# Phase B, the chunked state-space convolution: two groups of channels per turn, with PSUM layout, buffer rings, semaphore counts and the final evacuation reworked to match

A Trainium2 kernel in raw Bass, reviewed for correctness before it was run.

## The reference

~~~python
import numpy as np
import jax
import jax.numpy as jnp
def _softmax(x, axis=-1):
    return jax.nn.softmax(x, axis=axis)
def _gelu(x):
    return jax.nn.gelu(x, approximate=True)
def _silu(x):
    return jax.nn.silu(x)
def _sigmoid(x):
    return jax.nn.sigmoid(x)
def _layernorm(x, axis=-1, eps=1e-05):
    m = jnp.mean(x, axis=axis, keepdims=True)
    v = jnp.var(x, axis=axis, keepdims=True)
    return (x - m) / jnp.sqrt(v + eps)
def _scatter_add(tgt, idx, src, axis=0):
    return tgt.at[idx].add(src)
def _segment_sum(src, seg, n):
    return jax.ops.segment_sum(src, seg, n)
kernel_name = 'mk_sandwich_d1_jaxref_r4_dc91ae'
def setup_inputs(seed: int=0):
    np.random.seed(seed)
    _w = jnp.asarray
    def _L0_attn_setup():
        import jax, jax.numpy as jnp
        import numpy as np
        B, L, D, S, K, FF = (2, 1024, 256, 16, 3, 672)
        EPS = 1e-06
        def rmsnorm(x, w):
            var = jnp.mean(x * x, axis=-1, keepdims=True)
            return x * jax.lax.rsqrt(var + EPS) * w
        key = jax.random.key(seed)
        ks = jax.random.split(key, 12)
        return {'u': jax.random.normal(ks[0], (B, L, D), jnp.float32), 'pre_norm_w': jnp.ones((D,), jnp.float32), 'in_proj_w': jax.random.normal(ks[1], (3 * D, D), jnp.float32) * D ** (-0.5), 'short_w': jax.random.normal(ks[2], (3 * D, 1, K), jnp.float32) * 0.3, 'short_b': jax.random.normal(ks[3], (3 * D,), jnp.float32) * 0.02, 'log_poles': -(jax.random.uniform(ks[4], (D, S, 1), jnp.float32) * 0.3 + 0.001), 'residues': jax.random.normal(ks[5], (D, S), jnp.float32) * S ** (-0.5), 'D_skip': jax.random.normal(ks[6], (D,), jnp.float32) * 0.02, 'out_proj_w': jax.random.normal(ks[7], (D, D), jnp.float32) * D ** (-0.5), 'post_norm_w': jnp.ones((D,), jnp.float32), 'l1_w': jax.random.normal(ks[8], (FF, D), jnp.float32) * D ** (-0.5), 'l2_w': jax.random.normal(ks[9], (FF, D), jnp.float32) * D ** (-0.5), 'l3_w': jax.random.normal(ks[10], (D, FF), jnp.float32) * FF ** (-0.5)}
    _L0_attn_in = _L0_attn_setup()
    def _L0_ffn_setup():
        import jax, jax.numpy as jnp
        import numpy as np
        LORA_DIM = 16
        LORA_TOKEN_INDEX = 1
        B, S, D, H = (4, 512, 256, 1024)
        key = jax.random.key(seed)
        ks = jax.random.split(key, 6)
        x = jax.random.normal(ks[0], (B, S, D), dtype=jnp.float32)
        W1 = jax.random.normal(ks[1], (H, D), dtype=jnp.float32) * 0.02
        b1 = jnp.zeros((H,), dtype=jnp.float32)
        W2 = jax.random.normal(ks[2], (D, H), dtype=jnp.float32) * 0.02
        b2 = jnp.zeros((D,), dtype=jnp.float32)
        scale = jnp.asarray(0.001, dtype=jnp.float32)
        return {'x': x, 'W1': W1, 'b1': b1, 'W2': W2, 'b2': b2, 'scale': scale}
    _L0_ffn_in = _L0_ffn_setup()
    _d = {'L0_attn_u': _L0_attn_in['u'], 'L0_attn_pre_norm_w': _L0_attn_in['pre_norm_w'], 'L0_attn_in_proj_w': _L0_attn_in['in_proj_w'], 'L0_attn_short_w': _L0_attn_in['short_w'], 'L0_attn_short_b': _L0_attn_in['short_b'], 'L0_attn_log_poles': _L0_attn_in['log_poles'], 'L0_attn_residues': _L0_attn_in['residues'], 'L0_attn_D_skip': _L0_attn_in['D_skip'], 'L0_attn_out_proj_w': _L0_attn_in['out_proj_w'], 'L0_attn_post_norm_w': _L0_attn_in['post_norm_w'], 'L0_attn_l1_w': _L0_attn_in['l1_w'], 'L0_attn_l2_w': _L0_attn_in['l2_w'], 'L0_attn_l3_w': _L0_attn_in['l3_w'], 'L0_ffn_W1': _L0_ffn_in['W1'], 'L0_ffn_b1': _L0_ffn_in['b1'], 'L0_ffn_W2': _L0_ffn_in['W2'], 'L0_ffn_b2': _L0_ffn_in['b2'], 'L0_ffn_scale': _L0_ffn_in['scale']}
    _x0 = _d['L0_attn_u']
    _d['L0_attn_u'] = jax.random.normal(jax.random.fold_in(jax.random.key(seed), 1), (2, 4096, 256), dtype=_x0.dtype)
    del _x0
    return _d
def reference(L0_attn_u, L0_attn_pre_norm_w, L0_attn_in_proj_w, L0_attn_short_w, L0_attn_short_b, L0_attn_log_poles, L0_attn_residues, L0_attn_D_skip, L0_attn_out_proj_w, L0_attn_post_norm_w, L0_attn_l1_w, L0_attn_l2_w, L0_attn_l3_w, L0_ffn_W1, L0_ffn_b1, L0_ffn_W2, L0_ffn_b2, L0_ffn_scale):
    def _L0_attn_ref(u, pre_norm_w, in_proj_w, short_w, short_b, log_poles, residues, D_skip, out_proj_w, post_norm_w, l1_w, l2_w, l3_w):
        import jax, jax.numpy as jnp
        import numpy as np
        B, L, D, S, K, FF = (2, 1024, 256, 16, 3, 672)
        EPS = 1e-06
        def rmsnorm(x, w):
            var = jnp.mean(x * x, axis=-1, keepdims=True)
            return x * jax.lax.rsqrt(var + EPS) * w
        Lc = u.shape[1]
        z = rmsnorm(u, pre_norm_w) @ in_proj_w.T
        zc = z.transpose(0, 2, 1)
        z_pre = jax.lax.conv_general_dilated(zc, short_w, window_strides=(1,), padding=[(K - 1, 0)], dimension_numbers=('NCH', 'OIH', 'NCH'), feature_group_count=3 * D)
        z_pre = z_pre + short_b[None, :, None]
        x2, x1, v = jnp.split(z_pre, 3, axis=1)
        t = jnp.arange(Lc, dtype=jnp.float32)
        h = jnp.sum(residues[:, :, None] * jnp.exp(log_poles * t[None, None, :]), axis=1)
        xv = x1 * v
        n = 2 * Lc
        Xf = jnp.fft.rfft(xv, n=n)
        Hf = jnp.fft.rfft(h, n=n)
        yconv = jnp.fft.irfft(Xf * Hf[None], n=n)[..., :Lc]
        y = (yconv + xv * D_skip[None, :, None]) * x2
        y = y.transpose(0, 2, 1)
        y = y @ out_proj_w.T + u
        zm = rmsnorm(y, post_norm_w)
        mlp = jax.nn.gelu(zm @ l1_w.T) * (zm @ l2_w.T) @ l3_w.T
        return y + mlp
    def _L0_ffn_ref(x, W1, b1, W2, b2, scale):
        import jax, jax.numpy as jnp
        import numpy as np
        LORA_DIM = 16
        LORA_TOKEN_INDEX = 1
        B, S, D, H = (4, 512, 256, 1024)
        Bx, Sx, Dx = x.shape
        Hx = W1.shape[0]
        lt = jax.lax.dynamic_slice_in_dim(x, LORA_TOKEN_INDEX, LORA_DIM, axis=1)
        even = lt[:, ::2, :]
        odd = lt[:, 1::2, :]
        m1 = (even[:, :4, :, None] * odd[:, :4, None, :]).reshape(Bx, Hx, Dx)
        m2 = (even[:, 4:, :, None] * odd[:, 4:, None, :]).reshape(Bx, Dx, Hx)
        h = jnp.einsum('bsd,hd->bsh', x, W1) + scale * jnp.einsum('bsd,bhd->bsh', x, m1) + b1
        h = jax.nn.gelu(h, approximate=False)
        out = jnp.einsum('bsh,oh->bso', h, W2) + scale * jnp.einsum('bsh,boh->bso', h, m2) + b2
        return out
    x = L0_attn_u
    x = x + _layernorm(_L0_attn_ref(_layernorm(x, axis=-1), L0_attn_pre_norm_w, L0_attn_in_proj_w, L0_attn_short_w, L0_attn_short_b, L0_attn_log_poles, L0_attn_residues, L0_attn_D_skip, L0_attn_out_proj_w, L0_attn_post_norm_w, L0_attn_l1_w, L0_attn_l2_w, L0_attn_l3_w), axis=-1)
    x = x + _layernorm(_L0_ffn_ref(_layernorm(x, axis=-1), L0_ffn_W1, L0_ffn_b1, L0_ffn_W2, L0_ffn_b2, L0_ffn_scale), axis=-1)
    return x
_drawn_inputs = setup_inputs
def setup_inputs(seed=0):
    import zlib
    import numpy as np
    out = dict(_drawn_inputs(seed))
    spreads = {'L0_attn_pre_norm_w': (1.0, 0.2),
     'L0_attn_post_norm_w': (1.0, 0.2),
     'L0_ffn_b1': (0.0, 0.1),
     'L0_ffn_b2': (0.0, 0.1)}
    factors = {'L0_attn_short_b': 3.536, 'L0_attn_D_skip': 33.006}
    for name, (base, spread) in spreads.items():
        noise = np.random.default_rng([zlib.crc32(name.encode()), seed]).standard_normal(out[name].shape)
        drawn = base * np.exp(spread * noise) if base else spread * noise
        out[name] = jnp.asarray(drawn.astype(out[name].dtype))
    for name, factor in factors.items():
        out[name] = (out[name] * factor).astype(out[name].dtype)
    return out
~~~

## The kernel before

This version passed the check below.

Parts that the change does not touch are left out, as marked.

~~~python
from contextlib import ExitStack
import concourse.bass as bass
from concourse import mybir
ALU = mybir.AluOpType
ACT = mybir.ActivationFunctionType
F32 = mybir.dt.float32
F32R = mybir.dt.float32r
P = 128
B, L, D = 2, 4096, 256
TOKENS = B * L
KB = D // P
STATES = 16
TAPS = 3
ZB = 3 * D // P
CH = P
COLS = TOKENS // CH
BC = L // CH
FF = 672
FULL, REST = FF // P, FF % P
FB = FULL + 1
H = 1024
HB = H // P
EPS_LN, EPS_RMS = 1e-5, 1e-6
TA = 512
CA = TA // P
UA = TOKENS // TA
GC = P // STATES
GROUPS = D // GC
BCONSTS = 12
FIRST = GROUPS // 2
QUAD = 4
TOEPS_EARLY = 2
TC = 256
CC = TC // P
UC = TOKENS // TC
UCB = UC // B
LORA = 4
# ... lines 38 to 45 left out
def toeplitz_rows(taps_dram, g):
    return bass.AP(taps_dram.tensor, 2 * CH * GC * g, [[1, P], [2 * CH, GC], [1, CH]])
def toep_early(v, g):
    return v["wl3"][g][:].rearrange("p m o -> p (m o)")[:, 0:GC * CH].rearrange("p (c t) -> p c t", t=CH).bitcast(F32)
def build(nc, x, pre_w, in_w, short_w, short_b, lp_chan, lp_group, lp_flat, res_chan, res_group,
          d_skip, out_w, post_w, l1_w, l2_w, l3_w, w1, b1, w2, b2, scale, out):
    x2_dram = nc.dram_tensor("x2_scratch", (P, KB, TOKENS), F32, kind="Internal").ap()
    taps_dram = nc.dram_tensor("taps_scratch", (D, 2 * CH), F32, kind="Internal").ap()
    toep_dram = nc.dram_tensor("toep_scratch", (GROUPS - TOEPS_EARLY, P, GC, CH), F32, kind="Internal").ap()
    lora_dram = nc.dram_tensor("lora_scratch", (4 * LORA, D), F32, kind="Internal").ap()
    with ExitStack() as whole:
        def sb(ctx, name, shape, dt=F32):
            return ctx.enter_context(nc.sbuf_tensor(name, shape, dt))
        def ps(ctx, name, shape):
            return ctx.enter_context(nc.psum_tensor(name, shape, F32))
        def sem(ctx, name):
            return ctx.enter_context(nc.semaphore(name))
# ... lines 63 to 98 left out
def phase_a(nc, whole, sb, ps, sem, v):
# ... lines 100 to 102 left out
    POWERS = 16
    FIRST_POWERS, LAST_POWERS = 18, 3
    ROWS_HERE = 2
    OVER, SLOTS, XBUFS = TAPS - 1, 4, 3
    ORDER = (2, 4, 3, 5, 0, 1)
    NORMED = {2: (0,), 4: (1,), 5: (2, 3)}
    with ExitStack() as ctx:
# ... lines 110 to 147 left out
        S = {n: sem(ctx, "a_" + n) for n in names.split()}
        CHAIN = 9
# ... lines 150 to 176 left out
        def _(sp):
# ... lines 178 to 190 left out
            for u in range(UA):
                if u + XBUFS + 1 < UA:
                    load_rows(u + XBUFS + 1)
                if u == 2:
                    sp.dma_start(v["lpg"][:], v["lp_group"]).then_inc(v["poles_in"], 16)
                    sp.dma_start(v["rg"][:], v["res_group"]).then_inc(v["poles_in"], 16)
                    sp.dma_start(v["lpb_first"][:], bass.AP(v["lp_flat"].tensor, 0, [[0, P], [1, FIRST * P]])
                                 ).then_inc(v["poles_in"], 16)
                if u == LAST_POWERS + 3:
                    sp.wait_ge(S["taps_out"], 16)
                    for g in range(TOEPS_EARLY):
                        sp.dma_start(toep_early(v, g), toeplitz_rows(taps_dram, g)).then_inc(v["toep_early_in"], 16)
                if u > LAST_POWERS + 2:
                    for g in matrices_at(u):
# ... lines 205 to 215 left out
        def _(pool):
            nc.gpsimd.iota(back[:], [[-1, CH]], base=CH - 1, channel_multiplier=0,
                           allow_small_or_imprecise_dtypes=True).then_inc(S["consts"], 1)
            nc.gpsimd.memset(neg_half[:], -0.5).then_inc(S["consts"], 1)
            nc.gpsimd.memset(zero[:], 0.0).then_inc(S["consts"], 1)
            nc.gpsimd.memset(v["neg_one"][:], -1.0).then_inc(S["consts"], 1)
            nc.gpsimd.memset(ident[:], 1.0).then_inc(S["consts"], 1)
            pool.wait_ge(S["consts"], 5)
            nc.gpsimd.affine_select(ident[:], ident[:], [[-1, P]], ALU.is_equal, 0.0, base=0,
                                    channel_multiplier=1).then_inc(S["consts"], 1)
            def scan_consts():
                own, own_high, later = v["own"], v["own_high"], v["later"]
                nc.gpsimd.iota(v["to_end"][:], [[0, 1]], base=CH - 1, channel_multiplier=-1,
                               allow_small_or_imprecise_dtypes=True).then_inc(v["bconst"], 1)
                nc.gpsimd.iota(v["ahead"][:], [[-1, CH]], base=CH, channel_multiplier=0,
                               allow_small_or_imprecise_dtypes=True).then_inc(v["bconst"], 1)
                nc.gpsimd.memset(own[:], 1.0).then_inc(v["bconst"], 1)
                nc.gpsimd.memset(own_high[:], 1.0).then_inc(v["bconst"], 1)
                nc.gpsimd.memset(later[:], 1.0).then_inc(v["bconst"], 1)
                pool.wait_ge(v["bconst"], 5)
                nc.gpsimd.memset(later[:, :, :, 0:1], 0.0).then_inc(v["bconst"], 1)
                pair_rows, rows = 2 * STATES, [t[:].rearrange("p a (k b) j -> p a k (b j)", k=KB)
                                               for t in (own, own_high)]
# ... lines 239 to 248 left out
                pool.wait_ge(v["bconst"], 11)
                nc.gpsimd.memset(own[:, :, :, BC - 1:], 0.0).then_inc(v["bconst"], 1)
            def row_scales(u):
                cols = slice(u * CA, (u + 1) * CA)
# ... lines 253 to 314 left out
        def _(act):
# ... lines 316 to 320 left out
            act.wait_ge(lpc_in, 16)
            def powers(steps):
                for i in steps:
                    wait(act, S["tap_sum"], i - POWERS + 1)
                    s, kb = divmod(i, KB)
                    nc.scalar.activation(pole_pow[:, i % POWERS], back[:], ACT.Exp,
                                         scale=lpc[:, kb, s:s + 1]).then_inc(S["tap_exp"], 1)
            def norm_rows(u, chunks):
                act.wait_ge(x_in[u % XBUFS], 16 * (u // XBUFS + 1))
# ... lines 330 to 336 left out
            def turned_high(u, b):
                act.wait_ge(S["zt_done"], KB * u + b + 1)
                wait(act, S["z_mm"], ZB * (u - 1))
                nc.scalar.activation(zt[0][:, u % 2, b], ps_t[b][:], ACT.Copy).then_inc(S["zh_done"], 1)
            def first_tap(u, i):
                m, b = ORDER[i], ZB * u + i
# ... lines 343 to 356 left out
            def gate_rows(u, j):
                act.wait_ge(S["xt_done"], KB * u + j + 1)
                nc.scalar.activation(seq[:, :, j, u * CA:(u + 1) * CA],
                                     ps_x[j][:].rearrange("p c h -> p h c"), ACT.Copy).then_inc(S["xs_done"], 1)
            powers(powers_at(None)[:8])
            act.wait_ge(pre_in, 16)
# ... lines 363 to 372 left out
            for n in range(UA + 2):
# ... lines 374 to 384 left out
                if n == LAST_POWERS + 3:
                    act.wait_ge(v["poles_in"], 48)
                    act.wait_ge(v["bconst"], 2)
                    nc.scalar.activation(v["collect_first"][:], v["lpb_first"][:, 0:QUAD * P], ACT.Exp,
                                         scale=v["to_end"][:, 0:1]).then_inc(v["collect_early"], 1)
        @block.vector
        def _(dve):
# ... lines 392 to 406 left out
            def skip_tap():
                dve.wait_ge(S["tap_sum"], KB * STATES)
                for k in range(KB):
                    nc.vector.tensor_tensor(taps[:, k, CH - 1:CH], taps[:, k, CH - 1:CH],
# ... lines 411 to 444 left out
            for n in range(UA + 2):
                for i in range(ZB):
# ... lines 447 to 458 left out
                    if valid(n, UA) and i != 4:
                        dve.wait_ge(S["mid_done"], (ZB - 1) * n + (i if i < 4 else 4) + 1)
                        add_tap(n, i, 2, "conv_done")
                    if i in (0, 3):
                        long_taps(powers_at(n, i))
                if n == LAST_POWERS:
                    skip_tap()
        @block.tensor
        def _(pe):
            pe.wait_ge(S["consts"], 6)
            def turn_rows(u, b):
# ... lines 470 to 473 left out
                for c in range(CA):
                    mm = nc.tensor.transpose(ps_t[b][:, c * P:(c + 1) * P], zn[:, u % 2, c, b * P:(b + 1) * P], ident[:])
                mm.then_inc(S["zt_done"], 1)
            def turn_gated(u, j):
                pe.wait_ge(S["xv_done"], KB * u + j + 1)
                wait(pe, S["xs_done"], KB * (u - 1) + j + 1)
                for c in range(CA):
                    mm = nc.tensor.transpose(ps_x[j][:, c], xv[:, j, c * P:(c + 1) * P], ident[:])
                mm.then_inc(S["xt_done"], 1)
            def project(u, i):
                m, b = ORDER[i], ZB * u + i
# ... lines 485 to 491 left out
                for j, (w, r, k) in enumerate(passes):
                    mm = nc.tensor.matmul(slot(b)[:], win_r[w][:, k, m * P:(m + 1) * P], zt[r][:, u % 2, k],
                                          start=(j == 0), stop=(j == len(passes) - 1))
                mm.then_inc(S["z_mm"], 1)
            def keep_running(dst, count):
                for _ in range(count):
                    nc.tensor.transpose(dst, ident[:], ident[:])
            spare, last_spare = ps_z[SLOTS - 1][:, 0:P], ps_t[0][:, 0:P]
            keep_running(spare, 16)
# ... lines 501 to 511 left out
            for n in steps():
                for i in range(ZB):
                    if n == i == 0:
                        keep_running(spare, 4)
                        for b in range(KB):
                            pe.wait_ge(S["zh_done"], b + 1)
                            keep_running(spare, 4)
                    if valid(n, UA):
                        project(n, i)
                    if i == 1 and valid(n + 1, UA):
                        turn_rows(n + 1, 0)
                    if i == 2 and n == UA:
                        pe.wait_ge(S["zl_done"], KB * UA)
                        keep_running(last_spare, 11)
                    if i == 2 and valid(n - 1, UA):
                        turn_gated(n - 1, 1)
                    if i == 2 and n == UA:
                        keep_running(last_spare, 13)
                    if i == 3 and valid(n + 1, UA):
                        turn_rows(n + 1, 1)
                    if i == 4 and valid(n, UA):
                        turn_gated(n, 0)
def phase_b(nc, sb, ps, sem, v):
    seq, taps_dram = v["seq"], v["taps_dram"]
    lpg, rg, lpb_first, poles_in, bconst = (v[n] for n in "lpg rg lpb_first poles_in bconst".split())
    to_end, ahead, own, later = (v[n] for n in "to_end ahead own later".split())
    TOEPS, HALF = 8, P // 2
    PAIRS = GC // KB
    SEAM = GROUPS - 4
    with ExitStack() as ctx:
        lpb = sb(ctx, "lpb", [P, (GROUPS - FIRST) * P])
        pole_chunk = sb(ctx, "pole_chunk", [P, GROUPS])
        collect = sb(ctx, "collect", [P, 2, QUAD * P])
        spread = sb(ctx, "spread", [P, 2, CH])
        decay = sb(ctx, "decay", [P, 2, 2 * KB * B * BC])
        inflow = sb(ctx, "inflow", [P, 2, 2, KB * COLS])
        state = sb(ctx, "state", [P, 2, 2, KB * COLS])
        toep = sb(ctx, "toep", [P, TOEPS, GC, CH])
        raw = sb(ctx, "raw", [P, 2, KB, FF])
        post = sb(ctx, "post", [P, KB])
        ps_s = [ps(ctx, f"ps_s{i}", [P, KB * COLS]) for i in range(2)]
        ps_y = [ps(ctx, f"ps_y{i}", [P, 2, 512]) for i in range(2)]
        poles_more = sem(ctx, "poles_more")
        toep_in = [sem(ctx, f"toep_in{i}") for i in range(TOEPS)]
        post_in = sem(ctx, "post_in")
        raw_in = [sem(ctx, f"raw_in{i}") for i in range(2)]
        split = sem(ctx, "split")
        inflow_clear = sem(ctx, "inflow_clear")
        pole_done = sem(ctx, "pole_done")
        collect_done = sem(ctx, "collect_done")
        spread_done = sem(ctx, "spread_done")
        decay_done = sem(ctx, "decay_done")
        s_mm = sem(ctx, "s_mm")
        toep_mm = sem(ctx, "toep_mm")
        y_mm = sem(ctx, "y_mm")
        inflow_done = sem(ctx, "inflow_done")
        scan_done = sem(ctx, "scan_done")
        y_done = sem(ctx, "y_done")
        def gather_first(eng, k, c, pairs, done):
            row = k * COLS + c
            eng.dma_start(v["yin"][pairs, k, c * CH:(c + 1) * CH],
                          seq[row:row + 1, pairs].rearrange("p i k c -> p i (k c)")).then_inc(done, 16)
        def pairs_of(g):
            return slice(g * PAIRS, (g + 1) * PAIRS)
        block = ctx.enter_context(nc.Block())
        @block.sync
        def _(sp):
            def load(g):
                k = g - TOEPS_EARLY
                if k >= TOEPS:
                    sp.wait_ge(toep_mm, g - TOEPS + 1)
                sp.dma_start(toep[:, k % TOEPS], v["toep_dram"][k]).then_inc(toep_in[k % TOEPS], 16)
            sp.wait_ge(v["toep_written"], 16 * (GROUPS - TOEPS_EARLY))
            for g in range(TOEPS_EARLY, GROUPS):
                load(g)
                if g == FIRST // 2:
                    sp.dma_start(lpb[:], bass.AP(v["lp_flat"].tensor, FIRST * P, [[0, P], [1, (GROUPS - FIRST) * P]])
                                 ).then_inc(poles_more, 16)
            for i in range(2):
                sp.wait_ge(v["x2_out"][i], 16 * UA // 2)
            sp.dma_start(v["x2s"][:], v["x2_dram"][:, :, 0:TC]).then_inc(v["x2_in"], 16)
            sp.wait_ge(y_done, SEAM)
            for c in range(CC):
                gather_first(sp, 0, c, slice(0, SEAM * PAIRS), v["y_first"][0])
            sp.wait_ge(y_done, GROUPS)
            for c in range(CC):
                gather_first(sp, 0, c, slice(SEAM * PAIRS, P), v["y_first"][1])
            sp.wait_ge(v["x2_in"], 16)
        @block.gpsimd
        def _(pool):
            wout, wl3, wrest, wstack = v["wout"], v["wl3"], v["wrest"], v["wstack"]
            def flat(i):
                return raw[:, i].rearrange("p k f -> p (k f)")
            def load(k, dst, src):
                pool.dma_start(dst, src).then_inc(raw_in[k % 2], 16)
            def load_l(k, w):
                load(k, raw[:, k % 2], w.rearrange("(k p) f -> p k f", p=P))
            raw_out = raw[:, 0, :, 0:D]
            raw_l3 = flat(1)[:, 0:FULL * D].rearrange("p (m o) -> p m o", o=D)
            raw_stack = raw[0:3 * REST, 0, 0, 0:D]
            pool.dma_start(post[:], v["post_w"]).then_inc(post_in, 16)
            load_l(0, v["l2_w"])
            load_l(1, v["l1_w"])
            pool.wait_ge(post_in, 16)
            count = 0
            for k, (dst, at) in enumerate(((v["wl2"], 0), (v["wl1"], REST))):
                pool.wait_ge(raw_in[k], 16)
                for kk in range(KB):
                    nc.gpsimd.tensor_scalar(raw[:, k, kk], raw[:, k, kk], post[:, kk:kk + 1], 1.0,
                                            ALU.mult, ALU.mult).then_inc(split, 1)
                count += KB
                pool.wait_ge(split, count)
                parts = ((raw[:, k, :, 0:FULL * P], [w[:] for w in dst]),
                         (raw[:, k, :, FULL * P:], [w[:, :, at:at + REST] for w in wrest]))
                for piece, (high, low) in parts:
                    nc.gpsimd.tensor_copy(high, piece).then_inc(split, 1)
# ... lines 628 to 633 left out
                if k == 0:
                    load(0, raw_out, v["out_w"].rearrange("(k p) o -> p k o", p=P))
                else:
                    load(1, raw_l3, v["l3_w"][0:FULL * P].rearrange("(m p) o -> p m o", p=P))
            for k, (stage, high, low) in enumerate(((raw_out, wout[0][:], wout[1][:]),
                                                    (raw_l3, wl3[0][:], wl3[1][:]))):
                pool.wait_ge(raw_in[k], 32)
                if k == 1:
                    pool.wait_ge(toep_mm, TOEPS_EARLY)
                nc.gpsimd.tensor_copy(high, stage).then_inc(split, 1)
                count += 1
                pool.wait_ge(split, count)
                nc.gpsimd.tensor_tensor(low, stage, high.bitcast(F32), ALU.subtract).then_inc(split, 1)
                count += 1
                pool.wait_ge(split, count)
                if k == 0:
                    for q in range(3):
                        load(0, raw_stack[q * REST:(q + 1) * REST], v["l3_w"][FULL * P:])
            pool.wait_ge(raw_in[0], 32 + 48)
            nc.gpsimd.tensor_copy(wstack[:], raw_stack).then_inc(split, 1)
            count += 1
            pool.wait_ge(split, count)
            mid = slice(REST, 2 * REST)
            nc.gpsimd.tensor_tensor(wstack[mid], raw_stack[mid], wstack[mid].bitcast(F32), ALU.subtract
                                    ).then_inc(split, 1)
            count += 1
            pool.wait_ge(split, count)
            pool.wait_ge(y_done, SEAM)
            for c in range(CC):
                gather_first(pool, 1, c, slice(0, SEAM * PAIRS), v["y_first"][2])
            pool.wait_ge(v["y_first"][2], 16 * CC)
        @block.scalar
        def _(act):
            act.wait_ge(poles_in, 48)
            act.wait_ge(bconst, BCONSTS)
            def gather(q):
                wait(act, s_mm, QUAD * (q - 1))
                first = q * QUAD
                if first < FIRST:
                    poles = lpb_first[:, first * P:(first + QUAD) * P]
                else:
                    act.wait_ge(poles_more, 16)
                    poles = lpb[:, (first - FIRST) * P:(first - FIRST + QUAD) * P]
                nc.scalar.activation(collect[:, q % 2], poles, ACT.Exp, scale=to_end[:, 0:1]
                                     ).then_inc(collect_done, 1)
            def powers(g):
                wait(act, scan_done, g - 1)
                nc.scalar.activation(decay[:, g % 2], later[:].rearrange("p a c j -> p (a c j)"), ACT.Copy,
                                     scale=pole_chunk[:, g:g + 1]).then_inc(decay_done, 1)
                wait(act, y_mm, g - 1)
                nc.scalar.activation(spread[:, g % 2], ahead[:], ACT.Exp, scale=lpg[:, g:g + 1]
                                     ).then_inc(spread_done, 1)
            def take(g):
                act.wait_ge(y_mm, g + 1)
                nc.scalar.activation(seq[:, pairs_of(g)].rearrange("p (r a) k c -> p r (a k c)", r=2),
                                     ps_y[g % 2][:, :, 0:2 * P], ACT.Copy).then_inc(y_done, 1)
            nc.scalar.activation(pole_chunk[:], lpg[:], ACT.Exp, scale=float(CH)).then_inc(pole_done, 1)
            act.wait_ge(pole_done, 1)
            powers(0)
            powers(1)
            gather(1)
            for g in range(GROUPS):
                if 1 < g + 1 < GROUPS:
                    powers(g + 1)
                if valid(g - 1, GROUPS):
                    take(g - 1)
                if g % QUAD == 0 and 2 <= g // QUAD + 1 < GROUPS // QUAD:
                    gather(g // QUAD + 1)
            take(GROUPS - 1)
            act.wait_ge(y_done, GROUPS)
            for c in range(CC):
                gather_first(act, 1, c, slice(SEAM * PAIRS, P), v["y_first"][1])
        @block.vector
        def _(dve):
            dve.wait_ge(poles_in, 48)
            dve.wait_ge(bconst, BCONSTS)
            for i in range(2):
                nc.vector.memset(inflow[:, i, :, 0:1], 0.0).then_inc(inflow_clear, 1)
            dve.wait_ge(inflow_clear, 2)
            for g in range(GROUPS):
                dve.wait_ge(s_mm, g + 1)
                wait(dve, scan_done, g - 1)
                ends = ps_s[g % 2][:, 0:KB * COLS - 1].unsqueeze(1).broadcast_to([P, 2, KB * COLS - 1])
                nc.vector.scalar_tensor_tensor(inflow[:, g % 2, :, 1:], ends, rg[:, g:g + 1],
                                               own[:].rearrange("p a c j -> p a (c j)")[:, :, 0:KB * COLS - 1],
                                               ALU.mult, ALU.mult).then_inc(inflow_done, 1)
                dve.wait_ge(inflow_done, g + 1)
                dve.wait_ge(decay_done, g + 1)
                wait(dve, y_mm, g - 1)
                nc.vector.tensor_tensor_scan(state[:, g % 2].rearrange("p a c -> p (a c)"), decay[:, g % 2],
                                             inflow[:, g % 2].rearrange("p a c -> p (a c)"), 0.0,
                                             ALU.mult, ALU.add).then_inc(scan_done, 1)
        @block.tensor
        def _(pe):
            def states_of(g):
                if g < QUAD:
                    pe.wait_ge(v["collect_early"], 1)
                else:
                    pe.wait_ge(collect_done, g // QUAD)
                wait(pe, inflow_done, g - 1)
                for j in range(PAIRS):
                    at = (g % QUAD) * P + j * 2 * STATES
                    weights = v["collect_first"] if g < QUAD else collect[:, g // QUAD % 2]
                    mm = nc.tensor.matmul(ps_s[g % 2][j * 2 * STATES:(j + 1) * 2 * STATES],
                                          weights[:, at:at + 2 * STATES],
                                          seq[:, g * PAIRS + j].rearrange("p k c -> p (k c)"),
                                          start=True, stop=True)
                mm.then_inc(s_mm, 1)
            def out_of(g, j):
                return ps_y[g % 2][:, j // 2, (j % 2) * P:(j % 2 + 1) * P]
            states_of(0)
            for g in range(GROUPS):
                if valid(g + 1, GROUPS):
                    states_of(g + 1)
                k = g - TOEPS_EARLY
                if k < 0:
                    pe.wait_ge(v["toep_early_in"], 16 * TOEPS_EARLY)
                else:
                    pe.wait_ge(toep_in[k % TOEPS], 16 * (k // TOEPS + 1))
                matrix = toep_early(v, g) if k < 0 else toep[:, k % TOEPS]
                wait(pe, y_done, g - 1)
                for j in range(PAIRS):
                    for k in range(KB):
                        mm = nc.tensor.matmul(out_of(g, j)[k * HALF:(k + 1) * HALF],
                                              seq[:, g * PAIRS + j, k], matrix[:, KB * j + k],
                                              start=(j % 2 == 0), stop=False, skip_group_check=True)
                mm.then_inc(toep_mm, 1)
                pe.wait_ge(spread_done, g + 1)
                pe.wait_ge(scan_done, g + 1)
                for a in range(2):
                    for r in range(2):
                        rows = slice(r * HALF, (r + 1) * HALF)
                        mm = nc.tensor.matmul(out_of(g, 2 * r + a), state[rows, g % 2, a], spread[rows, g % 2],
                                              start=False, stop=(a == 1), skip_group_check=True)
                mm.then_inc(y_mm, 1)
            for _ in range(18):
                nc.tensor.transpose(ps_s[0][:], v["ident"][:], v["ident"][:])
def phase_c(nc, sb, ps, sem, v):
    ident, neg_half, seq = v["ident"], v["neg_half"], v["seq"]
    ln_scale, ln_shift, mark = v["norm_scale"][:, 0], v["norm_shift"][:, 0], v["mark"]
    wout, wl1, wl2, wl3 = v["wout"], v["wl1"], v["wl2"], v["wl3"]
    wrest, wstack = v["wrest"], v["wstack"]
    x2_dram, lora_dram, yin = v["x2_dram"], v["lora_dram"], v["yin"]
    FFN_AT, OUT_AT, KEPT = 2, 3, 3
    LAST, HIGHS_FIRST = UC - 1, 6
    PASSES = ((0, 0), (0, 1), (1, 0))
    PASSES_T = ((0, 0), (1, 0), (0, 1))
    ACT_HIGHS = FB - 2
    RING = 4
    FIRST_OUT = (14, 5, 3)
    BEFORE_TURN = {0: (8, 7, 8, 6), 2: (0, 0, 0, 6), 3: (0, 5, 0, 4), 19: (0, 5, 5, 5)}
    BEFORE_HIGH = {0: 9, 1: 10, 2: 10, 3: 9, 19: 9}
    BEFORE_LOW = {1: 13, 2: 7, 3: 13, 19: 10}
    BEFORE_DOWN = {0: (6, 6), 1: (4, 4)}
    HIDS = 3
    with ExitStack() as ctx:
        we1_high, we2_high = (sb(ctx, name, shape, F32R) for name, shape in
                              (("we1_h", [P, KB, H]), ("we2_h", [P, HB, D])))
        with ExitStack() as weights_made:
            base1 = sb(weights_made, "base1", [P, KB, H])
            base2 = sb(weights_made, "base2", [P, HB, D])
        we1 = [we1_high, sb(ctx, "we1_l", [P, KB, H], F32R)]
        we2 = [we2_high, sb(ctx, "we2_l", [P, HB, D], F32R)]
        b1s = sb(ctx, "b1s", [P, HB])
# ... lines 798 to 803 left out
        yrow = sb(ctx, "yrow", [P, 2, CC, D])
        rows = sb(ctx, "rows", [P, CC, D])
        zt = [sb(ctx, f"mt_{s}", [P, KB, TC], F32R) for s in "hl"]
        xt = [sb(ctx, f"xt_{s}", [P, KB, TC], F32R) for s in "hl"]
# ... lines 808 to 825 left out
        mark_act = sb(ctx, "mark_act", [P, 1])
        ps_t = ps(ctx, "ps_rt", [P, KB, TC])
        ps_o = ps(ctx, "ps_o", [P, CC, D])
        ps_m = ps(ctx, "ps_m", [P, CC, D])
        ps_w = ps(ctx, "ps_w", [P, CC, D])
        ring = [ps(ctx, f"ps_ring{i}", [P, 2, TC]) for i in range(RING)]
        names = """xa_in xb_in rows_out consts_in base2_in y_in yf_done yh_done yl_done o_mm
                   xhat_done yrow_done
# ... lines 834 to 838 left out
        S = {n: sem(ctx, "c_" + n) for n in names.split()}
# ... lines 840 to 843 left out
        PIECES = LORA + KB
        ADDS = 2 * LORA * KB
# ... lines 846 to 865 left out
        def _(sp):
# ... lines 867 to 878 left out
            def load_y(n):
                for k in range(KB):
                    for c in range(CC):
                        row = k * COLS + n * CC + c
                        sp.dma_start(yin[:, k, c * CH:(c + 1) * CH],
                                     seq[row:row + 1].rearrange("p i k c -> p i (k c)")).then_inc(S["y_in"], 16)
            sp.dma_start(xa[:], x_rows[0]).then_inc(S["xa_in"], 16)
            for n in steps():
# ... lines 887 to 891 left out
                if made is not None:
                    sp.wait_ge(S["xn_done"], CC * n)
                    sp.dma_start(lora_dram, rows[1:1 + 4 * LORA, 0, :]).then_inc(S["lora_out"], 16)
                    sp.wait_ge(S["lora_out"], 16 * (made + 1))
                    wait(sp, S["weight_add"], ADDS * made)
# ... lines 897 to 914 left out
                if n == -1:
# ... lines 916 to 918 left out
                    sp.dma_start(b1s[:], v["b1"]).then_inc(S["consts_in"], 16)
                    sp.dma_start(b2s[:], bass.AP(v["b2"].tensor, 0, [[0, P], [1, D]])).then_inc(S["consts_in"], 16)
                    sp.dma_start(scale_s[:], bass.AP(v["scale"].tensor, 0, [[0, P], [1, 1]])
                                 ).then_inc(S["consts_in"], 16)
# ... lines 923 to 925 left out
                if made:
                    load_base2(made)
            sp.wait_ge(S["rows_out"], 16 * (LAST + CC))
        @block.gpsimd
        def _(pool):
# ... lines 931 to 964 left out
        def _(act):
            def high_parts(made, pieces):
                for i in pieces:
                    adds = KB * (i + 1) if i < LORA else LORA * (KB + i - LORA + 1)
                    act.wait_ge(S["weight_add"], ADDS * made + adds)
                    src, high, low = piece(i)
                    nc.scalar.activation(high, src, ACT.Copy).then_inc(S["weight_high"], 1)
            def load_table(function):
                nc.scalar.activation(mark_act[:], neg_half[:, 0, 0:1], function)
# ... lines 974 to 979 left out
            def product_high(n, m):
# ... lines 981 to 983 left out
                high, src = product_views(m)[:2]
                nc.scalar.activation(high, src, ACT.Copy).then_inc(S["ph_done"], 1)
            def mlp_gate(n, m):
                act.wait_ge(S["ml_mm"], FB * n + m + 1)
# ... lines 988 to 996 left out
            def hidden(h):
# ... lines 998 to 1000 left out
                for m in range(HB):
# ... lines 1002 to 1010 left out
                    if m == 1:
                        act.wait_ge(S["hid_done"], b)
                        nc.scalar.activation(ht[0][:, 0], hid[:, 0], ACT.Copy).then_inc(S["hh_even"], 1)
            for n in steps():
                u, h, w = n - 1, n - FFN_AT, n - OUT_AT
# ... lines 1016 to 1035 left out
                if valid(u, UC):
                    act.wait_ge(S["xt_mm"], u + 1)
                    wait(act, S["h_mm"], HB * u)
                    nc.scalar.activation(xt[0][:], ps_t[:], ACT.Copy).then_inc(S["xh_done"], 1)
                if valid(n + 1, UC):
                    act.wait_ge(S["yrow_done"], n + 2)
# ... lines 1042 to 1049 left out
                    for c in range(CC):
                        nc.scalar.activation(rows[:, c], yrow[:, (n + 1) % 2, c], ACT.Copy,
                                             scale=sc[:, 3, c:c + 1]).then_inc(S["zm_done"], 1)
                    if valid(h, UC):
                        load_table(ACT.Gelu_apprx_tanh)
                    act.wait_ge(S["zt_mm"], n + 2)
                    wait(act, S["ml_mm"], FB * (n + 1))
                    nc.scalar.activation(zt[0][:], ps_t[:], ACT.Copy).then_inc(S["zh_done"], 1)
                    if not valid(n, UC):
                        load_table(ACT.Gelu_apprx_tanh)
# ... lines 1060 to 1065 left out
        def _(dve):
# ... lines 1067 to 1078 left out
            def gate_y(n, part):
                if part == 0:
                    if n == 0:
                        dve.wait_ge(v["y_first"][0], 16 * CC)
                        dve.wait_ge(v["y_first"][2], 16 * CC)
                        dve.wait_ge(v["y_first"][1], 16 * KB * CC)
                    else:
                        dve.wait_ge(S["y_in"], 16 * KB * CC * n)
# ... lines 1087 to 1142 left out
            def scaled_odd(made):
# ... lines 1144 to 1148 left out
                nc.vector.tensor_scalar(odd[:], odd[:], scale_s[:, 0:1], None, ALU.mult
                                        ).then_inc(S["odd_done"], 1)
            def add_rank_one(weights, row, col):
                nc.vector.scalar_tensor_tensor(weights, row, col, weights, ALU.mult, ALU.add
                                               ).then_inc(S["weight_add"], 1)
# ... lines 1154 to 1306 left out
        def _(pe):
            def product(out, lhs, rhs, blocks, closed=True, passes=PASSES, low_ready=None,
                        filler=0, highs_ready=()):
                todo = [(a, b, kk) for a, b in passes for kk in range(blocks)]
# ... lines 1311 to 1330 left out
            def mlp_block(n, m):
                if m >= RING:
                    pe.wait_ge(S["prod_done"], FB * n + m - RING + 1)
                else:
                    wait(pe, S["hid_done"], HB * (n - FFN_AT) - (1 if m == 0 else 0))
                if m == 0:
                    keep_running(BEFORE_HIGH.get(n, 0))
# ... lines 1338 to 1345 left out
                else:
                    mm = product(bank[0:2 * REST, 0], lambda a, kk: wrest[a][:, kk],
                                 lambda b, kk: zt[b][:, kk], KB)
                mm.then_inc(S["ml_mm"], 1)
            def out_projection(n):
                if n == 0:
                    keep_running(FIRST_OUT[0])
                    pe.wait_ge(v["y_first"][1], 16 * KB * CC)
                    keep_running(FIRST_OUT[1])
                    pe.wait_ge(S["yf_done"], 1)
# ... lines 1356 to 1360 left out
                for c in range(CC):
                    mm = product(ps_o[:, c], lambda a, kk: yt[a][:, kk, chunk(c)],
                                 lambda b, kk: wout[b][:, kk], KB,
                                 low_ready=(S["yl_done"], n + 1) if n == c == 0 else None)
                mm.then_inc(S["o_mm"], 1)
            def mlp_down(n):
                if n in BEFORE_DOWN:
# ... lines 1368 to 1373 left out
                for c in range(CC):
                    product(ps_m[:, c], lambda a, m: pt[a][:, m, chunk(c)],
                            lambda b, m: wl3[b][:, m], FULL, closed=False)
                    mm = nc.tensor.matmul(ps_m[:, c], pstack[:, chunk(c)], wstack[:],
                                          start=False, stop=True)
                mm.then_inc(S["m_mm"], 1)
            def ffn_up(h, n, first):
                pe.wait_ge(S["xl_done"], h + 1)
# ... lines 1382 to 1392 left out
            def ffn_down(h, c):
# ... lines 1394 to 1406 left out
                if c == CC - 1 or h == LAST:
                    mm.then_inc(S["w2_mm"], 1)
            def turn_scaled(n):
                if n in BEFORE_TURN:
# ... lines 1411 to 1421 left out
                wait(pe, S["zl_done"], n)
                transpose_unit(ps_t, rows).then_inc(S["zt_mm"], 1)
            def turn_second(u):
                pe.wait_ge(S["xn_done"], CC * (u + 1))
                pe.wait_ge(S["zl_done"], min(u + 2, UC))
                wait(pe, S["xl_done"], u)
                transpose_unit(ps_t, rows).then_inc(S["xt_mm"], 1)
            for n in steps():
                u, h = n - 1, n - FFN_AT
# ... lines 1431 to 1487 left out
def kernel(**inputs):
# ... lines 1489 to 1493 left out
    args = [nc.dram_tensor(f"in_{name}", a.shape, mybir.dt.from_np(a.dtype), kind="ExternalInput").ap()
            for name, a in laid.items()]
    out = nc.dram_tensor("out", (TOKENS, D), F32, kind="ExternalOutput").ap()
# ... lines 1497 to 1500 left out
~~~

## The change

Phase B handled the 32 groups one at a time. It now takes two per turn, 16 turns in all, so that one ScalarE copy evacuates a whole pair of PSUM banks and the engines hand over half as often. The rings for `spread`, `decay`, `inflow` and `state` grow from two slots to four, and each PSUM bank holds the results of both groups side by side. The last turn's output is split between ScalarE and VectorE, so that the gathers feeding phase C can start sooner.

~~~diff
--- before.py
+++ after.py
@@ -536,22 +536,24 @@
     lpg, rg, lpb_first, poles_in, bconst = (v[n] for n in "lpg rg lpb_first poles_in bconst".split())
     to_end, ahead, own, later = (v[n] for n in "to_end ahead own later".split())
     TOEPS, HALF = 8, P // 2
     PAIRS = GC // KB
-    SEAM = GROUPS - 4
+    SIDES, TURNS = 2, GROUPS // 2
+    SEAM = TURNS - 2
+    LAST = TURNS - 1
     with ExitStack() as ctx:
         lpb = sb(ctx, "lpb", [P, (GROUPS - FIRST) * P])
         pole_chunk = sb(ctx, "pole_chunk", [P, GROUPS])
         collect = sb(ctx, "collect", [P, 2, QUAD * P])
-        spread = sb(ctx, "spread", [P, 2, CH])
-        decay = sb(ctx, "decay", [P, 2, 2 * KB * B * BC])
-        inflow = sb(ctx, "inflow", [P, 2, 2, KB * COLS])
-        state = sb(ctx, "state", [P, 2, 2, KB * COLS])
+        spread = sb(ctx, "spread", [P, 2 * SIDES, CH])
+        decay = sb(ctx, "decay", [P, 2 * SIDES, 2 * KB * B * BC])
+        inflow = sb(ctx, "inflow", [P, 2 * SIDES, 2, KB * COLS])
+        state = sb(ctx, "state", [P, 2 * SIDES, 2, KB * COLS])
         toep = sb(ctx, "toep", [P, TOEPS, GC, CH])
         raw = sb(ctx, "raw", [P, 2, KB, FF])
         post = sb(ctx, "post", [P, KB])
-        ps_s = [ps(ctx, f"ps_s{i}", [P, KB * COLS]) for i in range(2)]
-        ps_y = [ps(ctx, f"ps_y{i}", [P, 2, 512]) for i in range(2)]
+        ps_s = [ps(ctx, f"ps_s{i}", [P, SIDES, KB * COLS]) for i in range(2)]
+        ps_y = [ps(ctx, f"ps_y{i}", [P, 2, SIDES, 2 * P]) for i in range(2)]
         poles_more = sem(ctx, "poles_more")
         toep_in = [sem(ctx, f"toep_in{i}") for i in range(TOEPS)]
         post_in = sem(ctx, "post_in")
         raw_in = [sem(ctx, f"raw_in{i}") for i in range(2)]
@@ -566,14 +568,16 @@
         y_mm = sem(ctx, "y_mm")
         inflow_done = sem(ctx, "inflow_done")
         scan_done = sem(ctx, "scan_done")
         y_done = sem(ctx, "y_done")
+        y_last = sem(ctx, "y_last")
         def gather_first(eng, k, c, pairs, done):
             row = k * COLS + c
             eng.dma_start(v["yin"][pairs, k, c * CH:(c + 1) * CH],
                           seq[row:row + 1, pairs].rearrange("p i k c -> p i (k c)")).then_inc(done, 16)
-        def pairs_of(g):
-            return slice(g * PAIRS, (g + 1) * PAIRS)
+        def taken(n):
+            return seq[:, n * SIDES * PAIRS:(n + 1) * SIDES * PAIRS].rearrange(
+                "p (h r a) k c -> p r h (a k c)", h=SIDES, r=2)
         block = ctx.enter_context(nc.Block())
         @block.sync
         def _(sp):
             def load(g):
@@ -591,12 +595,13 @@
                 sp.wait_ge(v["x2_out"][i], 16 * UA // 2)
             sp.dma_start(v["x2s"][:], v["x2_dram"][:, :, 0:TC]).then_inc(v["x2_in"], 16)
             sp.wait_ge(y_done, SEAM)
             for c in range(CC):
-                gather_first(sp, 0, c, slice(0, SEAM * PAIRS), v["y_first"][0])
-            sp.wait_ge(y_done, GROUPS)
+                gather_first(sp, 0, c, slice(0, SEAM * SIDES * PAIRS), v["y_first"][0])
+            sp.wait_ge(y_done, TURNS)
+            sp.wait_ge(y_last, 1)
             for c in range(CC):
-                gather_first(sp, 0, c, slice(SEAM * PAIRS, P), v["y_first"][1])
+                gather_first(sp, 0, c, slice(SEAM * SIDES * PAIRS, P), v["y_first"][1])
             sp.wait_ge(v["x2_in"], 16)
         @block.gpsimd
         def _(pool):
             wout, wl3, wrest, wstack = v["wout"], v["wl3"], v["wrest"], v["wstack"]
@@ -659,116 +664,136 @@
             count += 1
             pool.wait_ge(split, count)
             pool.wait_ge(y_done, SEAM)
             for c in range(CC):
-                gather_first(pool, 1, c, slice(0, SEAM * PAIRS), v["y_first"][2])
+                gather_first(pool, 1, c, slice(0, SEAM * SIDES * PAIRS), v["y_first"][2])
             pool.wait_ge(v["y_first"][2], 16 * CC)
         @block.scalar
         def _(act):
             act.wait_ge(poles_in, 48)
             act.wait_ge(bconst, BCONSTS)
             def gather(q):
-                wait(act, s_mm, QUAD * (q - 1))
+                wait(act, s_mm, QUAD // SIDES * (q - 1))
                 first = q * QUAD
                 if first < FIRST:
                     poles = lpb_first[:, first * P:(first + QUAD) * P]
                 else:
                     act.wait_ge(poles_more, 16)
                     poles = lpb[:, (first - FIRST) * P:(first - FIRST + QUAD) * P]
                 nc.scalar.activation(collect[:, q % 2], poles, ACT.Exp, scale=to_end[:, 0:1]
                                      ).then_inc(collect_done, 1)
-            def powers(g):
-                wait(act, scan_done, g - 1)
-                nc.scalar.activation(decay[:, g % 2], later[:].rearrange("p a c j -> p (a c j)"), ACT.Copy,
-                                     scale=pole_chunk[:, g:g + 1]).then_inc(decay_done, 1)
-                wait(act, y_mm, g - 1)
-                nc.scalar.activation(spread[:, g % 2], ahead[:], ACT.Exp, scale=lpg[:, g:g + 1]
-                                     ).then_inc(spread_done, 1)
-            def take(g):
-                act.wait_ge(y_mm, g + 1)
-                nc.scalar.activation(seq[:, pairs_of(g)].rearrange("p (r a) k c -> p r (a k c)", r=2),
-                                     ps_y[g % 2][:, :, 0:2 * P], ACT.Copy).then_inc(y_done, 1)
+            def decays(n):
+                for g in range(n * SIDES, (n + 1) * SIDES):
+                    wait(act, scan_done, g - 2 * SIDES + 1)
+                    nc.scalar.activation(decay[:, g % (2 * SIDES)], later[:].rearrange("p a c j -> p (a c j)"),
+                                         ACT.Copy, scale=pole_chunk[:, g:g + 1]).then_inc(decay_done, 1)
+            def spreads(n):
+                wait(act, y_mm, n - 1)
+                for g in range(n * SIDES, (n + 1) * SIDES):
+                    nc.scalar.activation(spread[:, g % (2 * SIDES)], ahead[:], ACT.Exp, scale=lpg[:, g:g + 1]
+                                         ).then_inc(spread_done, 1)
+            def take(n):
+                act.wait_ge(y_mm, n + 1)
+                if n < LAST:
+                    nc.scalar.activation(taken(n), ps_y[n % 2][:], ACT.Copy).then_inc(y_done, 1)
+                else:
+                    nc.scalar.activation(taken(n)[:, 0], ps_y[n % 2][:, 0], ACT.Copy).then_inc(y_done, 1)
             nc.scalar.activation(pole_chunk[:], lpg[:], ACT.Exp, scale=float(CH)).then_inc(pole_done, 1)
             act.wait_ge(pole_done, 1)
-            powers(0)
-            powers(1)
+            for n in range(2):
+                decays(n)
+                spreads(n)
             gather(1)
-            for g in range(GROUPS):
-                if 1 < g + 1 < GROUPS:
-                    powers(g + 1)
-                if valid(g - 1, GROUPS):
-                    take(g - 1)
-                if g % QUAD == 0 and 2 <= g // QUAD + 1 < GROUPS // QUAD:
-                    gather(g // QUAD + 1)
-            take(GROUPS - 1)
-            act.wait_ge(y_done, GROUPS)
+            for n in range(TURNS):
+                if 1 < n + 1 < TURNS:
+                    decays(n + 1)
+                if valid(n - 1, TURNS):
+                    take(n - 1)
+                if 1 < n + 1 < TURNS:
+                    spreads(n + 1)
+                q = n * SIDES // QUAD + 1
+                if n * SIDES % QUAD == 0 and 2 <= q < GROUPS // QUAD:
+                    gather(q)
+            take(LAST)
+            act.wait_ge(y_done, TURNS)
+            act.wait_ge(y_last, 1)
             for c in range(CC):
-                gather_first(act, 1, c, slice(SEAM * PAIRS, P), v["y_first"][1])
+                gather_first(act, 1, c, slice(SEAM * SIDES * PAIRS, P), v["y_first"][1])
         @block.vector
         def _(dve):
             dve.wait_ge(poles_in, 48)
             dve.wait_ge(bconst, BCONSTS)
-            for i in range(2):
-                nc.vector.memset(inflow[:, i, :, 0:1], 0.0).then_inc(inflow_clear, 1)
-            dve.wait_ge(inflow_clear, 2)
+            nc.vector.memset(inflow[:, :, :, 0:1], 0.0).then_inc(inflow_clear, 1)
+            dve.wait_ge(inflow_clear, 1)
             for g in range(GROUPS):
-                dve.wait_ge(s_mm, g + 1)
-                wait(dve, scan_done, g - 1)
-                ends = ps_s[g % 2][:, 0:KB * COLS - 1].unsqueeze(1).broadcast_to([P, 2, KB * COLS - 1])
-                nc.vector.scalar_tensor_tensor(inflow[:, g % 2, :, 1:], ends, rg[:, g:g + 1],
+                n, at = g // SIDES, g % (2 * SIDES)
+                dve.wait_ge(s_mm, n + 1)
+                wait(dve, scan_done, g - 2 * SIDES + 1)
+                ends = ps_s[n % 2][:, g % SIDES, 0:KB * COLS - 1].unsqueeze(1).broadcast_to([P, 2, KB * COLS - 1])
+                nc.vector.scalar_tensor_tensor(inflow[:, at, :, 1:], ends, rg[:, g:g + 1],
                                                own[:].rearrange("p a c j -> p a (c j)")[:, :, 0:KB * COLS - 1],
                                                ALU.mult, ALU.mult).then_inc(inflow_done, 1)
                 dve.wait_ge(inflow_done, g + 1)
                 dve.wait_ge(decay_done, g + 1)
-                wait(dve, y_mm, g - 1)
-                nc.vector.tensor_tensor_scan(state[:, g % 2].rearrange("p a c -> p (a c)"), decay[:, g % 2],
-                                             inflow[:, g % 2].rearrange("p a c -> p (a c)"), 0.0,
+                wait(dve, y_mm, n - 1)
+                nc.vector.tensor_tensor_scan(state[:, at].rearrange("p a c -> p (a c)"), decay[:, at],
+                                             inflow[:, at].rearrange("p a c -> p (a c)"), 0.0,
                                              ALU.mult, ALU.add).then_inc(scan_done, 1)
+            dve.wait_ge(y_mm, TURNS)
+            nc.vector.tensor_copy(taken(LAST)[:, 1], ps_y[LAST % 2][:, 1]).then_inc(y_last, 1)
         @block.tensor
         def _(pe):
-            def states_of(g):
-                if g < QUAD:
+            def states_of(n):
+                q = n * SIDES // QUAD
+                if q == 0:
                     pe.wait_ge(v["collect_early"], 1)
                 else:
-                    pe.wait_ge(collect_done, g // QUAD)
-                wait(pe, inflow_done, g - 1)
-                for j in range(PAIRS):
-                    at = (g % QUAD) * P + j * 2 * STATES
-                    weights = v["collect_first"] if g < QUAD else collect[:, g // QUAD % 2]
-                    mm = nc.tensor.matmul(ps_s[g % 2][j * 2 * STATES:(j + 1) * 2 * STATES],
-                                          weights[:, at:at + 2 * STATES],
-                                          seq[:, g * PAIRS + j].rearrange("p k c -> p (k c)"),
-                                          start=True, stop=True)
+                    pe.wait_ge(collect_done, q)
+                wait(pe, inflow_done, (n - 1) * SIDES)
+                weights = v["collect_first"] if q == 0 else collect[:, q % 2]
+                for g in range(n * SIDES, (n + 1) * SIDES):
+                    for j in range(PAIRS):
+                        at = (g % QUAD) * P + j * 2 * STATES
+                        mm = nc.tensor.matmul(ps_s[n % 2][j * 2 * STATES:(j + 1) * 2 * STATES, g % SIDES],
+                                              weights[:, at:at + 2 * STATES],
+                                              seq[:, g * PAIRS + j].rearrange("p k c -> p (k c)"),
+                                              start=(g % SIDES == 0), stop=(g % SIDES == SIDES - 1),
+                                              skip_group_check=True)
                 mm.then_inc(s_mm, 1)
             def out_of(g, j):
-                return ps_y[g % 2][:, j // 2, (j % 2) * P:(j % 2 + 1) * P]
+                return ps_y[g // SIDES % 2][:, j // 2, g % SIDES, (j % 2) * P:(j % 2 + 1) * P]
             states_of(0)
-            for g in range(GROUPS):
-                if valid(g + 1, GROUPS):
-                    states_of(g + 1)
-                k = g - TOEPS_EARLY
-                if k < 0:
-                    pe.wait_ge(v["toep_early_in"], 16 * TOEPS_EARLY)
-                else:
-                    pe.wait_ge(toep_in[k % TOEPS], 16 * (k // TOEPS + 1))
-                matrix = toep_early(v, g) if k < 0 else toep[:, k % TOEPS]
-                wait(pe, y_done, g - 1)
-                for j in range(PAIRS):
-                    for k in range(KB):
-                        mm = nc.tensor.matmul(out_of(g, j)[k * HALF:(k + 1) * HALF],
-                                              seq[:, g * PAIRS + j, k], matrix[:, KB * j + k],
-                                              start=(j % 2 == 0), stop=False, skip_group_check=True)
-                mm.then_inc(toep_mm, 1)
-                pe.wait_ge(spread_done, g + 1)
-                pe.wait_ge(scan_done, g + 1)
-                for a in range(2):
-                    for r in range(2):
-                        rows = slice(r * HALF, (r + 1) * HALF)
-                        mm = nc.tensor.matmul(out_of(g, 2 * r + a), state[rows, g % 2, a], spread[rows, g % 2],
-                                              start=False, stop=(a == 1), skip_group_check=True)
+            for n in range(TURNS):
+                if valid(n + 1, TURNS):
+                    states_of(n + 1)
+                wait(pe, y_done, n - 1)
+                for g in range(n * SIDES, (n + 1) * SIDES):
+                    k = g - TOEPS_EARLY
+                    if k < 0:
+                        pe.wait_ge(v["toep_early_in"], 16 * TOEPS_EARLY)
+                    else:
+                        pe.wait_ge(toep_in[k % TOEPS], 16 * (k // TOEPS + 1))
+                    matrix = toep_early(v, g) if k < 0 else toep[:, k % TOEPS]
+                    for j in range(PAIRS):
+                        for i in range(KB):
+                            mm = nc.tensor.matmul(out_of(g, j)[i * HALF:(i + 1) * HALF],
+                                                  seq[:, g * PAIRS + j, i], matrix[:, KB * j + i],
+                                                  start=(g % SIDES == 0 and j % 2 == 0), stop=False,
+                                                  skip_group_check=True)
+                    mm.then_inc(toep_mm, 1)
+                pe.wait_ge(spread_done, (n + 1) * SIDES)
+                pe.wait_ge(scan_done, (n + 1) * SIDES)
+                for g in range(n * SIDES, (n + 1) * SIDES):
+                    at = g % (2 * SIDES)
+                    for a in range(2):
+                        for r in range(2):
+                            rows = slice(r * HALF, (r + 1) * HALF)
+                            mm = nc.tensor.matmul(out_of(g, 2 * r + a), state[rows, at, a], spread[rows, at],
+                                                  start=False, stop=(a == 1 and g % SIDES == SIDES - 1),
+                                                  skip_group_check=True)
                 mm.then_inc(y_mm, 1)
             for _ in range(18):
-                nc.tensor.transpose(ps_s[0][:], v["ident"][:], v["ident"][:])
+                nc.tensor.transpose(ps_s[0][:, 0], v["ident"][:], v["ident"][:])
 def phase_c(nc, sb, ps, sem, v):
     ident, neg_half, seq = v["ident"], v["neg_half"], v["seq"]
     ln_scale, ln_shift, mark = v["norm_scale"][:, 0], v["norm_shift"][:, 0], v["mark"]
     wout, wl1, wl2, wl3 = v["wout"], v["wl1"], v["wl2"], v["wl3"]
~~~

## The check

The check is the build for the chip, then a run in the instruction-level simulator with its race detector on. The run must end, and the outputs must be finite and agree with the reference within bounds. The ways it can end:

A. it passes
B. a data race: two accesses to the same memory (SBUF, PSUM or DRAM) that nothing orders, a PSUM bank conflict among them
C. a semaphore race: a wait that different increments can meet, or an increment or clear that is not ordered with a wait and can change what the wait sees
D. deadlock or hang: instructions wait on each other for ever, whether the build finds the cycle, the simulator stops, or the run times out
E. NaN or inf turns up in an output or on the way
F. wrong values: finite, but they differ from the reference by more than the check allows
G. a read of memory that was never written or still holds another tile's data, or an access out of bounds
H. the build refuses the kernel: no space, an operand or instruction that the hardware rules do not allow, or a check of the builder such as low-precision accumulation
I. the chip stops the program with an error

## The review, before the run

Constants: GROUPS 32, SIDES 2, TURNS 16, PAIRS 4, SEAM 14, LAST 15, QUAD 4. Turn n holds groups 2n and 2n+1.

**PSUM written-bits.** This is the riskiest idea in the change. Each `ps_y` bank now holds 2 × 256 fp32, exactly 2 KiB.
- Only `g % SIDES == 0 and j % 2 == 0` starts a group. For j=0 and j=2, the two `i` matmuls clear partitions 0–63 and 64–127 of their bank.
- Every later Toeplitz matmul of the turn writes columns not yet touched, finds clear bits and overwrites. The state matmuls come after both groups' Toeplitz matmuls and add.
- The Trainium skill's page "PSUM — Partial Sum Buffer" gives the zero region as the whole 2 KiB bank times the written quadrants. The old code already relied on this for odd j.
- In `ps_s`, each j is its own 32-row quadrant. Side 0 starts it, and side 1 overwrites other columns and stops it.
- The last matmul into each bank and quadrant carries `stop`, and the group check is skipped.

**Bank conflicts.**
- `ps_s` alternates by `n % 2`, and `states_of(n)` waits for `inflow_done` ≥ 2(n-1). That covers every read of turn n-2.
- `ps_y[n % 2]` waits for `y_done` ≥ n-1, which is the take of turn n-2.
- In the last turn ScalarE reads `ps_y[1][:, 0]` and VectorE reads `ps_y[1][:, 1]`, which are different banks.
- The closing transposes into `ps_s[0][:, 0]` follow `scan_done` ≥ 32, so every VectorE read of `ps_s` is finished.
- Six banks are used if each tensor starts its own bank.

**Four-slot rings, slot g % 4, last used by g-4.**
- `decay` and `inflow` wait for `scan_done` ≥ g-3, which is the scan of g-4.
- `spread` and `state` wait for `y_mm` ≥ n-1, which is turn n-2.
- `collect[q % 2]` waits for `s_mm` ≥ 2(q-1), the last turn that used quad q-2.
- The tensor engine waits for `spread_done` and `scan_done` ≥ 2(n+1).

**Toeplitz ring.** `toep_mm` still rises once per group, so `g - TOEPS + 1` remains right. GpSimd's wait for `TOEPS_EARLY` still covers both early matrices in `wl3`.

**Deadlock.**
- ScalarE's iteration n needs the scans of turn n-1, then `y_mm` ≥ n, and then issues `spreads(n + 1)`.
- PE turn n needs spreads from iteration n-1 and takes up to n-2.
- `states_of(4)`, issued in PE turn 3, needs `gather(2)`. ScalarE runs it in iteration 2, after `y_mm` ≥ 2.
- Gathers 1 to 7 are each issued once. No cycle was found.

**Evacuation layout.** `taken` maps pair n·8 + h·4 + 2r + a to `[p, r, h, (a k c)]`. `out_of` uses bank j//2 = r, side h and half a, so the two agree. The strides of a, k and c are 128, 64 and 1, so they merge.

**Seam and finish.**
- 14·2·4 = 112 pairs, the same split as the old 28·4.
- `y_done` reaches 16 because both branches of `take` increment it.
- The final SP and ScalarE gathers also wait for `y_last`, so VectorE's half is visible to them and to phase C.

**Uninitialised reads.** A single memset clears column 0 of all four `inflow` slots and is waited for. The scalar_tensor_tensor writes columns 1 to 127. Both scan inputs are complete.

**Numerics.** The products are unchanged in kind, and each output element adds its terms in the same order. The VectorE copy is fp32 to fp32.

**Space and layout.** The rings add about 7 KiB per partition: 1 for `spread`, and 2 each for `decay`, `inflow` and `state`. From visible shapes, phase B with the persistent tensors comes to roughly 188 KiB, an estimate because many allocations are left out. That is below the usable 208 KiB or so.

The place that deserves the least trust is the shifted SBUF layout. `toep` and `raw` move up, and phase A's last two x2 stores are waited for only inside phase B through `x2_out`. If a store's source buffer belongs to phase A and lies in the newly covered 7 KiB, a race could appear. Nothing shown indicates that it does.

Chances: A 87%, B 4%, C 1%, D 2%, E 0.5%, F 2%, G 0.5%, H 2.5%, I 0.5%.

Forecast: A

## The result

The version passed the check. It also gave the right result on a Trainium2 chip.

## Which parts matter

Each of these was run through the same check:

- the change without its part at lines 595 to 663 (from `gather_first(sp, 0, c, slice(0, SEAM * PAIRS), v["y_first"][0])`) of the kernel before: deadlocked ("DeadlockException: Deadlock detected! / simulate(): machine quiescent with 5 timeline(s) still parked — deadlock: /   core 0 I-3496: parked on SemWait { wait: SyncWait { sync_type: semaphore, id: 170, ant_name: Some("y_done"), wait_mode: sem_ge_imm, wait_value: Some(32), wait_reg: None }, receive_overhead_ns: 0 }")
- the change without its part at lines 710 to 770 (from `for i in range(2):`) of the kernel before: was refused by the build ("IndexError: slice (Some(0), Some(127), None) for dimension 1 is out of range [0, 2] for [128, 2, 128] /   line 1512, in kernel: build(nc, *args, out) /   line 97, in build: phase_b(nc, sb, ps, sem, locals())")

## Why

The version passed the race-detecting simulator run and gave the right result on a chip. The ordering below is read from the code. The two runs with a part left out test two of the points.

**Written-bits in `ps_y`.** This is the tightest place. `ps(ctx, f"ps_y{i}", [P, 2, SIDES, 2 * P])` gives each bank 2 × 256 fp32, exactly 2 KiB, so both groups of a turn share it. The first matmul into each bank and partition half carries `start=(g % SIDES == 0 and j % 2 == 0)`. Every later Toeplitz matmul of the turn lands on columns whose bits are clear and overwrites. All state matmuls run after both groups' Toeplitz loops and add.

The slip would have been to keep the old `start=(j % 2 == 0)`. The second group's start would then clear the first group's bits in the same bank. The first group's state matmuls would overwrite the Toeplitz sum instead of adding to it. The skill page "PSUM — Partial Sum Buffer" says such a mistake gives wrong numbers without an error. This variant was not run.

`ps_s` is less exposed. Each j has its own 32-row quadrant, which the two sides share in different columns. Each product there is one matmul, and nothing adds to it afterwards.

**`y_done` now counts turns.** `take(n)` increments it once per turn in either branch, so it ends at 16. SP's waits became `sp.wait_ge(y_done, TURNS)` and `sp.wait_ge(y_last, 1)`.

The run without the part at lines 595 to 663 shows the coupling. There SP gathers after `sp.wait_ge(y_done, SEAM)` and then stands at `sp.wait_ge(y_done, GROUPS)`, which needs 32. ScalarE's last increment comes from `take(LAST)` and is the sixteenth. No later instruction raises the semaphore, and the run deadlocked with `y_done` and `wait_value: Some(32)`. This is a missing supply, not two engines holding each other. The message printed names one of the five parked timelines.

**Shape of `ps_s`.** The run without the part at lines 710 to 770 was refused. The old `ps_s[g % 2][:, 0:KB * COLS - 1]` slices a dimension that is now 2 long. It shows that this reader had to follow the layout. It tests no ordering.

**Four-slot rings.** Slot `g % 4` was last used by group g-4.
- `decay` and `inflow` wait for `scan_done` ≥ g-3, the scan of that group.
- `spread` and `state` wait for `y_mm` ≥ n-1, which covers turn n-2, where g-4 lies.

For `decay`, one count less would let a slot be rewritten before its last reader is known to be done. The `spread` wait repeats the one in the `take` just before it, and the `s_mm` wait ahead of each `inflow` write already follows PE's `scan_done` wait of turn n-2. This was not run.

**`seq` rewritten in place.** `taken(n)` stores over the pairs that PE read as the input of turn n. `states_of(n)` and the Toeplitz loop both precede the matmul that raises `y_mm` to n+1, and `take` waits for that value. VectorE's copy waits for `y_mm` ≥ 16.

**Split last evacuation.** ScalarE reads `ps_y[n % 2][:, 0]` and VectorE reads `ps_y[LAST % 2][:, 1]`. These are different banks, and the results go to different pairs of `seq`. The final SP and ScalarE gathers wait for `y_last` as well as `y_done`. Without the `y_last` wait, a gather could read VectorE's pairs before they are written. This was not run.

**Not settled.** No run isolates the start flags, the ring counts or `y_last`. How the allocator places the smaller `ps_s` tensors is not printed, so the review's six-bank count remains conditional. The printed code also does not show what the new SBUF addresses overlay from phase A. The passing run reported no race.

## On a chip

A simulator pass is no run on the chip, where ScalarE and VectorE may read `ps_y` at the same time in the last turn. The PSUM skill page reports that accesses to different banks run clean, and the code places the two reads in different banks. The right result on the chip agrees, though the number of chip runs is not shown.

## The review in hindsight

The forecast of A was right. The deciding step was the written-bits trace: "Only `g % SIDES == 0 and j % 2 == 0` starts a group", followed by the point that state matmuls "come after both groups' Toeplitz matmuls and add". It closed the place where two groups share a zero region and later matmuls still add; in `ps_s` two groups share one too, but nothing adds.

"`y_done` reaches 16 because both branches of `take` increment it" was the second. The deadlock in the first run with a part left out confirms that this count matters.

There is one real gap. The review never closed the write-after-read on `seq`, which `taken(n)` overwrites in place after PE has used it as input. The `y_mm` wait in `take` orders it, and a line should have said so.

The place named as least trustworthy, the shifted SBUF layout against phase A's stores, produced no race. The review had marked it as unsupported by anything shown.

## What to carry to other kernels

When a loop is changed to handle two units per trip, check the unit of every semaphore and of each wait on it, since some here still count groups and others now count turns: one wait left counting groups while the increments count turns deadlocked the variant that was run. When two accumulation groups that are open at once come to share a PSUM bank, let only the first matmul of each round into each bank and quadrant clear the bits, and check that later groups use disjoint columns. A layout change must reach every reader; the build caught one that did not follow here, but by the PSUM skill page a wrong start flag gives wrong numbers without an error.
